# A change to a kernel

A Trainium2 kernel in raw Bass. Each change is traced through the code before it is run; then its result is given, and at the end why.

## The inputs

From the reference program:

~~~python
kernel_name = 'mk_recurrent_d1_jaxref_r4_da2846'
_drawn_inputs = setup_inputs
def setup_inputs(seed: int=0):
    np.random.seed(seed)
    _w = jnp.asarray
    def _L0_attn_setup():
        import jax, jax.numpy as jnp
        import numpy as np
        D_IN = 512
        D_OUT = 512
        NUM_HEADS = 16
        HEAD_DIM = D_OUT // NUM_HEADS
        BLOCK_SIZE = 512
        BATCH = 4
        key = jax.random.key(seed)
        k_x, k_q, k_k, k_v, k_o = jax.random.split(key, 5)
        scale = 1.0 / np.sqrt(D_IN)
        return {'x': jax.random.normal(k_x, (BATCH, BLOCK_SIZE, D_IN), dtype=jnp.float32), 'Wq': jax.random.normal(k_q, (D_OUT, D_IN), dtype=jnp.float32) * scale, 'Wk': jax.random.normal(k_k, (D_OUT, D_IN), dtype=jnp.float32) * scale, 'Wv': jax.random.normal(k_v, (D_OUT, D_IN), dtype=jnp.float32) * scale, 'Wo': jax.random.normal(k_o, (D_OUT, D_OUT), dtype=jnp.float32) * scale}
    _L0_attn_in = _L0_attn_setup()
    def _L0_ffn_setup():
        import jax, jax.numpy as jnp
        import numpy as np
        B, S, D, H = (4, 512, 512, 2048)
        def fwht(x):
            orig_shape = x.shape
            n = orig_shape[-1]
            x = x.reshape(-1, n)
            h = 1
            while h < n:
                xb = x.reshape(-1, n // (2 * h), 2, h)
                a = xb[:, :, 0, :]
                b = xb[:, :, 1, :]
                x = jnp.stack([a + b, a - b], axis=2).reshape(-1, n)
                h *= 2
            scale = jnp.asarray(1.0 / np.sqrt(n), dtype=x.dtype)
            return (x * scale).reshape(orig_shape)
        key = jax.random.key(seed)
        kx, k1, k2, k3 = jax.random.split(key, 4)
        x = jax.random.normal(kx, (B, S, D), dtype=jnp.float32)
        W1 = jax.random.normal(k1, (H, D), dtype=jnp.float32) * (1.0 / np.sqrt(D))
        W2 = jax.random.normal(k2, (D, H), dtype=jnp.float32) * (1.0 / np.sqrt(H))
        W3 = jax.random.normal(k3, (H, D), dtype=jnp.float32) * (1.0 / np.sqrt(D))
        return {'x': x, 'W1': W1, 'W2': W2, 'W3': W3}
    _L0_ffn_in = _L0_ffn_setup()
    _d = {'L0_attn_x': _L0_attn_in['x'], 'L0_attn_Wq': _L0_attn_in['Wq'], 'L0_attn_Wk': _L0_attn_in['Wk'], 'L0_attn_Wv': _L0_attn_in['Wv'], 'L0_attn_Wo': _L0_attn_in['Wo'], 'L0_ffn_W1': _L0_ffn_in['W1'], 'L0_ffn_W2': _L0_ffn_in['W2'], 'L0_ffn_W3': _L0_ffn_in['W3']}
    _x0 = _d['L0_attn_x']
    _d['L0_attn_x'] = jax.random.normal(jax.random.fold_in(jax.random.key(seed), 1), (2, 1024, 512), dtype=_x0.dtype)
    del _x0
    return _d
def setup_inputs(seed=0):
    import zlib
    import numpy as np
    out = dict(_drawn_inputs(seed))
    spreads = {}
    factors = {}
    for name, (base, spread) in spreads.items():
        noise = np.random.default_rng([zlib.crc32(name.encode()), seed]).standard_normal(out[name].shape)
        drawn = base * np.exp(spread * noise) if base else spread * noise
        out[name] = jnp.asarray(drawn.astype(out[name].dtype))
    for name, factor in factors.items():
        out[name] = (out[name] * factor).astype(out[name].dtype)
    return out
~~~

## The kernel

This version passes the check below. Parts that the changes do not touch are left out, as marked.

~~~python
import concourse.bass as bass
from concourse import mybir
from contextlib import ExitStack
F32 = mybir.dt.float32
F32R = mybir.dt.float32r
F16 = mybir.dt.float16
BF16 = mybir.dt.bfloat16
ALU = mybir.AluOpType
ACT = mybir.ActivationFunctionType
AX = mybir.AxisListType
P = 128
B, S, D = 2, 1024, 512
HID = 2048
NH, DH = 16, 32
KT = D // P
JT = HID // P
NT = S // P
W = 512
NC = S // W
TPC = W // P
# ... lines 21 to 23 left out
MASKED = -1e38
VC = 66
# ... lines 26 to 31 stand in the diff
NE, NP = 4, 8
SLOTS = NH * NS
# ... lines 34 to 39 left out
LOWEST = -3e38
COPY_AT = [7, 3]
# ... lines 42 to 48 stand in the diff
GMM = 3 * KT
FFN_ALL = NH * GROUPS * GMM
def ffn_upto(g):
    even, last = SLOTS - NS, SLOTS + 2
    if g < even:
        return FFN_PRE + (g + 1) * GROUPS * GMM // NS
    done = FFN_PRE + even * GROUPS * GMM // NS
    return min(FFN_ALL, done + (FFN_ALL - done) * (g + 1 - even) // (last + 1 - even))
# ... lines 57 to 63 stand in the diff
    with ctx:
        def sb(name, shape, dt, stack=ctx):
            return stack.enter_context(nc.sbuf_tensor(name, shape, dt))
# ... lines 67 to 70 left out
        ident = sb("ident", [P, P], F32)
        had_r = sb("had_r", [P, P], F32R)
        v_scale = sb("v_scale", [P, D], F32)
        v_unscale = sb("v_unscale", [P, KT], F32)
# ... lines 75 to 80 stand in the diff
        stats = sb("stats", [P, NT, 6], F32)
        mv = sb("mv", [P, NT, 2], F32)
# ... lines 83 to 90 left out
        with ExitStack() as r:
            qk_st = [sb(f"qk_st{i}", [P, 2, S], F32R, r) for i in (1, 2)]
        wo_hi = sb("wo_hi", [P, KT, D], F32R)
        wo_lo = sb("wo_lo", [P, KT, D], F32R)
# ... lines 95 to 112 stand in the diff
            p_hi = [sb(f"p_hi{i}", [P, W], F16, r) for i in range(NP)]
            p_lo = [sb(f"p_lo{i}", [P, W], F16, r) for i in range(NP)]
            gate_t = sb("gate_t", [P, W], F32, r)
            o_sb = [sb(f"o_sb{i}", [P, TPC, VN], F32, r) for i in range(NC)]
            rden = [sb(f"rden{i}", [P, TPC], F32, r) for i in range(NC)]
            qk_st.insert(0, sb("qk_st0", [P, 2, S], F32R, r))
# ... lines 119 to 129 stand in the diff
        SB = [bank("s0"), bank("s1")]
        M = bank("m", 2)
        X = bank("xs")
        O = bank("o")
# ... lines 134 to 138 left out
        split_hi, split_lo = sem("split_hi"), sem("split_lo")
# ... lines 140 to 143 left out
        proj_ps, proj_hi_done, proj_lo_done = (sem(n) for n in ("proj_ps", "proj_hi_done", "proj_lo_done"))
# ... lines 145 to 148 left out
        qk_stored = [sem(f"qk_stored{i}") for i in range(NB)]
        wht_loaded, wht_step, wht_stored = sem("wht_loaded"), sem("wht_step"), sem("wht_stored")
        ones_ready = sem("ones_ready")
# ... lines 152 to 154 left out
        scores_ps, exp_done, mask_done, p_hi_done, p_lo_done, pv_done = (
            sem(n) for n in ("scores_ps", "exp_done", "mask_done", "p_hi_done", "p_lo_done", "pv_done"))
        max_begun, mask_begun = sem("max_begun"), sem("mask_begun")
        o_copied, rden_done, sum_done, ctx_done = (
            sem(n) for n in ("o_copied", "rden_done", "sum_done", "ctx_done"))
        w13_in, w13_hi_done, w13_lo_done = sem("w13_in"), sem("w13_hi_done"), sem("w13_lo_done")
        ffn_ps, tanh_done, gate_done, hidden_done = (
# ... lines 162 to 169 stand in the diff
        h_hi_done = [sem(f"h_hi_done{i}") for i in range(2)]
# ... lines 171 to 178 left out
        NQ = 2 * KT
        def stage_no(b, i):
            return b * (NQ + JT) + i
        def split_no(b, i):
            return b * NQ + i
# ... lines 184 to 192 left out
        def end_phase(e, n):
            e.drain().then_inc(phase_done, 1)
            e.wait_ge(phase_done, ENGINES * n)
        QK_GROUPS = ([(c, m, o) for c in range(NC - 1) for m in range(2) for o in range(KT)]
                     + [(NC - 1, m, o) for o in range(KT) for m in range(2)])
        NQK = len(QK_GROUPS)
        NG = NQK + NT
# ... lines 200 to 206 stand in the diff
        def max_bank(t):
            return M[:].rearrange("p b w -> p (b w)") if t >= TPC else X[:, 0, :]
        def diagonal(s):
            c, k = STEPS[s]
            return k - c * TPC if k >= c * TPC else None
        def stacks_loaded(n):
# ... lines 213 to 221 stand in the diff
        def max_slots(j):
# ... lines 223 to 235 left out
        def _(sp):
            begin_at_one(sp, *y_stored)
            def load_weight(b, i):
                if i >= 3:
                    sp.wait_ge(split_lo, split_no(b, i) - 2)
# ... lines 241 to 254 left out
            def load_slab(s):
# ... lines 256 to 259 left out
            def store_slab(s):
# ... lines 261 to 267 stand in the diff
                    if i == KT + 1:
                        sp.dma_start(wv_raw[:], wv.rearrange("(k p) d -> p k d", p=P)).then_inc(wv_in, 16)
                if b == 0:
# ... lines 271 to 278 stand in the diff
                        step(slab)
                    if g == KT:
# ... lines 281 to 291 stand in the diff
                if b > 0:
# ... lines 293 to 298 left out
            def store_maxima(n):
                sp.wait_ge(m_lo_done, n + 1)
                for row, part in ((STACK, m_hi), (STACK + 1, m_lo)):
                    sp.dma_start(q_st[n % NH % 3][row:row + 1, :].rearrange("o (t p) -> o t p", p=P).bitcast(F32),
                                 part[:].bitcast(F32)).then_inc(m_in, 16)
            def heads(b):
                n0 = b * NH
                for j in range(NH):
                    n = n0 + j
                    if j + 2 < NH:
# ... lines 309 to 318 stand in the diff
                for half in range(2):
# ... lines 320 to 322 left out
                sp.wait_ge(p_lo_done, (n0 + NH) * NS)
                if b == 0:
                    sp.wait_ge(wht_stored, D // P * 16)
# ... lines 326 to 330 left out
            def tail(b):
                if b == 0:
                    for a in range(3, JT + 5):
# ... lines 334 to 336 left out
                        if a >= 5:
                            sp.wait_ge(g_lo_done, a - 4)
                            for part, src in ((0, g_hi), (1, g_lo)):
                                sp.dma_start(g_dram[part, :, a - 5, :].bitcast(F32),
# ... lines 341 to 346 stand in the diff
                    sp.dma_start(x_in[i][:], x[b, bass.ds(t * P, P), :]).then_inc(x_again[i], 16)
# ... lines 348 to 353 stand in the diff
                    sp.wait_ge(attn_ps, (b + 1) * NT)
# ... lines 355 to 365 left out
            load_slab(0)
# ... lines 367 to 377 stand in the diff
            pool.memset(causal[:], 0.0).then_inc(const_ready, 1)
            pool.wait_ge(const_ready, 2)
            pool.affine_select(out=ident[:], in_=ident[:], compare_op=ALU.not_equal, fill=1.0, base=0,
# ... lines 381 to 384 left out
            def slab_step(s, st, half, part):
                if s == D // P - 1:
                    src, dst = (wht_in[1], wht_in[0]) if st % 2 == 0 else (wht_in[0], wht_in[1])
                else:
                    src, dst = (wht_in[s % 2], wht_mid) if st % 2 == 0 else (wht_mid, wht_in[s % 2])
                h = 1 << st
                sv = src[:].rearrange("p (g two h) d -> p g two (h d)", two=2, h=h)
                dv = dst[:].rearrange("p (g two h) d -> p g two (h d)", two=2, h=h)
                n = JT // 2 // h
                if st == 0:
                    pool.wait_ge(wht_loaded, (s + 1) * 16)
                    if s == D // P - 1:
                        pool.wait_ge(wht_stored, s * 16)
                if s > 0 or st > 0:
                    pool.wait_ge(wht_step, s * 16 + st * 4)
                if n > 1:
                    at = (slice(None), slice(part * n // 2, (part + 1) * n // 2))
                    o, a, c = dv[at][:, :, half, :], sv[at][:, :, 0, :], sv[at][:, :, 1, :]
                else:
# ... lines 404 to 411 stand in the diff
            def mask(q):
                pool.wait_ge(exp_done, q + 1)
# ... lines 414 to 422 left out
            def combine(n, c):
                pool.wait_ge(o_copied, n * NC + c + 1)
                pool.tensor_tensor(o_sb[c][:, :, 0:DH], o_sb[c][:, :, 0:DH], o_sb[c][:, :, DH:2 * DH], ALU.add
                                   ).then_inc(sum_done, 1)
                pool.wait_ge(rden_done, n * NC + c + 1)
                pool.wait_ge(sum_done, n * NC + c + 1)
                j = n % NH
                pool.tensor_tensor(ctx_nat[:, c * TPC:(c + 1) * TPC, j * DH:(j + 1) * DH], o_sb[c][:, :, 0:DH],
                                   rden[c][:].unsqueeze(2).broadcast_to([P, TPC, DH]), ALU.mult
                                   ).then_inc(ctx_done, 1)
            def heads(b):
                for j in range(NH):
# ... lines 435 to 439 left out
                    if j + 1 < NH:
# ... lines 441 to 446 stand in the diff
                        mask(n * NS + s)
                        if b == 0 and 2 <= j < 10 and s >= NS - 2:
                            slab_step(D // P - 1, j // 2 - 1, j % 2, s - NS + 2)
                combine(b * NH + NH - 1, 1)
            for b in range(B):
                pool.memset(vparts[:, :, :, 2 * DH:VN], 1.0).then_inc(ones_ready, 1)
                if b == 0:
                    pool.memset(ones_r[:].bitcast(F32), 1.0).then_inc(ones_ready, 1)
                    pool.wait_ge(xn_done, NT)
                    transform_slab(0)
                    transform_slab(1)
# ... lines 458 to 468 stand in the diff
                k = stage_no(b, i)
                act.wait_ge(stage_in[k % 3], stage_count(k))
                act.activation(w_hi[i // KT][:, i % KT, :], stage[k % 3][:], ACT.Copy).then_inc(split_hi, 1)
            def split_wv(b, kt):
                act.wait_ge(wv_scaled, b * KT + kt + 1)
                act.activation(w_hi[2][:, kt, :], wv_raw[:, kt, :], ACT.Copy).then_inc(wv_hi_done, 1)
# ... lines 475 to 478 left out
            def project(b):
                def xt(t):
                    act.wait_ge(xt_ps, b * NT + t + 1)
                    act.activation(xt_hi[:, :, t * P:(t + 1) * P],
                                   SB[t % 2][:, 0, :].rearrange("p (k c) -> p k c", k=KT), ACT.Copy
                                   ).then_inc(xt_hi_done, 1)
# ... lines 485 to 491 stand in the diff
                    root(b, 0)
                for t in range(TPC):
# ... lines 494 to 508 left out
                if b == 0:
                    act.wait_ge(had_in, 16)
                    act.activation(had_r[:], had[:], ACT.Copy).then_inc(had_ready, 1)
                for t in range(NT):
                    g = NQK + t
                    act.wait_ge(proj_ps, b * NG + g + 1)
                    act.activation(vparts[:, t, :, 0:DH], group_bank(g).rearrange("p (h d) -> p h d", h=NH),
                                   ACT.Copy).then_inc(proj_hi_done, 1)
                    if t == MT_BEFORE - 1:
                        maxima_hi(b * NH)
            def exp(q):
# ... lines 520 to 523 left out
                act.activation(expd[q % NE][:, 0:end - need], SB[q % 2][:, 0, need - start:end - start],
                               ACT.Exp).then_inc(exp_done, 1)
            def probs_hi(q):
                n, s = divmod(q, NS)
                _, need, end = score_cols(*STEPS[s])
                act.wait_ge(exp_done, q + 1)
# ... lines 530 to 534 left out
            def copy_o(n, c):
                act.wait_ge(pv_done, n * NS + (NS if c else TPC))
# ... lines 537 to 539 left out
            def tanh(n, c):
                act.wait_ge(ffn_ps, n * GROUPS + 2 * c + 1)
                after(act, hidden_done, n * NC + c)
                act.activation(gate_t[:], F[0][:, 0, :], ACT.Tanh, scale=0.5).then_inc(tanh_done, 1)
            def w13_high(n):
                act.wait_ge(w13_in, (n + 1) * 16)
                after(act, ffn_ps, (n - 1) * GROUPS)
                act.activation(w13_hi[n % 2][:], w13[:], ACT.Copy).then_inc(w13_hi_done, 1)
            def wo_high(b, kt):
                if kt == 0:
                    act.wait_ge(scores_ps, (b * NH + NH - 2) * NS)
# ... lines 551 to 553 left out
            def maxima_hi(n):
                act.wait_ge(mt_ps, n + 1)
                after(act, m_in, n * 32)
                act.activation(m_hi[:], X[0:NT, 0, 0:P], ACT.Copy, scale=-1.0).then_inc(m_hi_done, 1)
# ... lines 558 to 563 stand in the diff
                        copy_o(n0 + j, 0)
                    if s == COPY_AT[1] and j > 0:
                        copy_o(n0 + j - 1, 1)
# ... lines 567 to 573 left out
                    if s == W13_AT and j + 1 < NH:
                        w13_high(n0 + j + 1)
                    if g in WO_PLAN:
# ... lines 577 to 582 stand in the diff
                        act.wait_ge(h_used[i], 1 + t + b * NT)
                        act.activation(h_hi[i][:], hidden[:, i * (JT // 2):(i + 1) * (JT // 2), bass.ds(t * P, P)],
                                       ACT.Copy).then_inc(h_hi_done[i], 1)
                def w2_high(a):
                    k = stage_no(0, NQ) + a
                    act.wait_ge(stage_in[k % 3], stage_count(k))
# ... lines 589 to 604 stand in the diff
                            for a in (2 * t, 2 * t + 1):
                                act.wait_ge(had_ps, a + 1)
                                act.activation(g_hi[:, a, :], F[a % 2][:, 0, :], ACT.Copy, scale=W2_SCALE
# ... lines 608 to 617 stand in the diff
                    act.activation(y[i][:], F[i][:, 0, :], ACT.Tanh, scale=0.5).then_inc(silu_t, 1)
# ... lines 619 to 626 left out
                gate(NT // 2 - 1, 0)
# ... lines 628 to 638 stand in the diff
            def split_weight(b, i):
                k = stage_no(b, i)
                dve.wait_ge(split_hi, split_no(b, i) + 1)
                hi, lo = w_hi[i // KT], w_lo[i // KT]
                dve.tensor_tensor(lo[:, i % KT, :], stage[k % 3][:], hi[:, i % KT, :].bitcast(F32),
                                  ALU.subtract).then_inc(split_lo, 1)
# ... lines 645 to 700 left out
            def project(b):
# ... lines 702 to 706 left out
                def qk(g):
                    dve.wait_ge(proj_hi_done, b * NG + g + 1)
                    ps, hi = group_bank(g), qk_hi[g % NB][:].bitcast(F32)
                    dve.scalar_tensor_tensor(qk_lo[g % NB][:], ps, SCALE if QK_GROUPS[g][1] == 0 else 1.0, hi,
                                             ALU.mult, ALU.subtract).then_inc(proj_lo_done, 1)
# ... lines 712 to 725 left out
                for g in range(TPC, NQK):
# ... lines 727 to 740 left out
                            scale_wv(b, kt)
# ... lines 742 to 749 stand in the diff
                        maxima(b * NH, r)
                    g = NQK + t
# ... lines 752 to 757 stand in the diff
                t = MAX_ORDER[r]
# ... lines 759 to 764 left out
            def maxima_lo(n):
                dve.wait_ge(m_hi_done, n + 1)
                dve.scalar_tensor_tensor(m_lo[:], X[0:NT, 0, 0:P], -1.0, m_hi[:].bitcast(F32), ALU.mult,
                                         ALU.subtract).then_inc(m_lo_done, 1)
            def probs_lo(q):
                _, need, end = score_cols(*STEPS[q % NS])
                dve.wait_ge(p_hi_done, q + 1)
                dve.tensor_tensor(p_lo[q % NP][:, 0:end - need], expd[q % NE][:, 0:end - need],
                                  p_hi[q % NP][:, 0:end - need], ALU.subtract).then_inc(p_lo_done, 1)
            def wo_low(b, kt):
                if kt == 0:
                    dve.wait_ge(scores_ps, (b * NH + NH - 1) * NS)
# ... lines 777 to 780 left out
            def denominators(n, c):
                dve.wait_ge(o_copied, n * NC + c + 1)
                dve.reciprocal(rden[c][:], o_sb[c][:, :, 2 * DH]).then_inc(rden_done, 1)
            def gate(n, c):
                dve.wait_ge(tanh_done, n * NC + c + 1)
                dve.scalar_tensor_tensor(gate_t[:], gate_t[:], 1.0, F[0][:, 0, :], ALU.add, ALU.mult
                                         ).then_inc(gate_done, 1)
            def hide(n, c):
                dve.wait_ge(gate_done, n * NC + c + 1)
                dve.wait_ge(ffn_ps, n * GROUPS + 2 * c + 2)
                if n == 3 * KT and c == 0:
                    dve.wait_ge(wht_stored, D // P * 16)
                dve.tensor_tensor(hidden[:, n % NH:n % NH + 1, c * W:(c + 1) * W], gate_t[:].unsqueeze(1),
                                  F[1][:], ALU.mult).then_inc(hidden_done, 1)
            def heads(b):
                n0 = b * NH
                for g in range(SLOTS + DRAIN):
# ... lines 798 to 806 left out
                    for jf, c, m in GROUP_PLAN.get(g - 1, []):
                        if m == 0:
                            gate(n0 + jf, c)
                        else:
                            hide(n0 + jf, c)
                    if g - 1 in WO_PLAN:
# ... lines 813 to 818 stand in the diff
                        dve.wait_ge(h_hi_done[i], t + (b * NT + 1))
                        dve.tensor_tensor(h_lo[i][:],
                                          hidden[:, i * (JT // 2):(i + 1) * (JT // 2), bass.ds(t * P, P)],
                                          h_hi[i][:].bitcast(F32), ALU.subtract).then_inc(h_lo_done[i], 1)
                def w2_low(a):
# ... lines 824 to 826 left out
                        dve.wait_ge(had_ps, a - 1)
# ... lines 828 to 839 stand in the diff
                        for a in (2 * t, 2 * t + 1):
# ... lines 841 to 859 left out
                dve.wait_ge(attn_done, (b + 1) * NT)
# ... lines 861 to 872 left out
                finish(NT // 2 - 1, 1)
# ... lines 874 to 884 stand in the diff
            def three(o, a_hi, a_lo, b_hi, b_lo, first, last):
# ... lines 886 to 888 left out
            def transpose_xn(b, t):
# ... lines 890 to 892 left out
                for kt in range(KT):
                    mm = pe.transpose(SB[t % 2][:, 0, kt * P:(kt + 1) * P], xb[:, t, kt * P:(kt + 1) * P],
                                      ident[:])
                mm.then_inc(xt_ps, 1)
            def project(b):
                def group(g):
                    if g >= 4:
                        pe.wait_ge(proj_lo_done, b * NG + g - 3)
                    o = group_bank(g)
                    if g < NQK:
                        c, m, r = QK_GROUPS[g]
                        pe.wait_ge(xt_lo_done, b * NT + (c + 1) * TPC)
                        pe.wait_ge(split_lo, split_no(b, (m + 1) * KT))
# ... lines 906 to 908 left out
                    for kt in range(KT):
# ... lines 910 to 915 left out
                        mm = three(o, *a, *v, kt == 0, kt == KT - 1)
# ... lines 917 to 943 left out
            def transpose_v_scale():
                pe.wait_ge(v_scale_step, 3)
                for kt in range(KT):
                    mm = pe.transpose(M[:, 1, kt * P:(kt + 1) * P], v_scale[:, kt * P:(kt + 1) * P], ident[:])
                mm.then_inc(unscale_ps, 1)
            def maxima(n, r):
# ... lines 950 to 957 left out
                for at in range(0, end, W):
                    width = min(W, max(end - at, 2 * P))
                    mm = pe.matmul(max_bank(t)[:, at:at + width], q[0:STACK, t * P:(t + 1) * P],
                                   k[0:STACK, at:at + width], start=True, stop=True)
                mm.then_inc(max_ps, 1)
            def transpose_maxima(n):
                pe.wait_ge(max_done, (n + 1) * NT)
                pe.transpose(X[0:NT, 0, 0:P], mx[n % 2][:], ident[:]).then_inc(mt_ps, 1)
            def scores(q):
# ... lines 967 to 972 left out
                pe.matmul(SB[q % 2][:, 0, 0:end - start], k_st[n % NH % 3][0:STACK + 2, k * P:(k + 1) * P],
                          q_st[n % NH % 3][0:STACK + 2, start:end], start=True, stop=True).then_inc(scores_ps, 1)
            def context(q):
# ... lines 976 to 981 stand in the diff
                v = vparts[:, k, n % NH, 0:VN]
                for t in range(need // P, end // P):
# ... lines 984 to 987 left out
                    mm = pe.matmul(o, p_lo[q % NP][:, at:at + P], v, start=False, stop=t == k,
                                   skip_group_check=True)
                mm.then_inc(pv_done, 1)
            def ffn(n, first, end):
                for i in range(first, end):
# ... lines 993 to 1001 left out
                    mm = pe.matmul(F[m][:, 0, :], w, v, start=k == 0, stop=k == GMM - 1)
                    if k == GMM - 1:
                        mm.then_inc(ffn_ps, 1)
# ... lines 1005 to 1010 stand in the diff
                    at = ffn_upto(g - 1)
# ... lines 1012 to 1018 left out
                    if g % 4 == 2 and 4 <= g < SLOTS + 4:
                        for q in range(g - 6, g - 2):
# ... lines 1021 to 1037 stand in the diff
                    pe.matmul(F[a % 2][:, 0, :], had_r[:], w2_hi[a % 2], start=True, stop=False)
                    pe.matmul(F[a % 2][:, 0, :], had_r[:], w2_lo[a % 2], start=False, stop=True
                              ).then_inc(had_ps, 1)
                def attention_out(t):
                    if t == 0:
                        pe.wait_ge(wo_lo_done, (b + 1) * KT)
                    pe.wait_ge(ct_lo_done, b * NT + t + 1)
                    if t >= 2:
                        pe.wait_ge(attn_done, b * NT + t - 1)
                    for kt in range(KT):
# ... lines 1048 to 1061 stand in the diff
                    for h in range(2):
                        pe.wait_ge(h_lo_done[h], t + (b * NT + 1))
                        for k in range(JT // 2):
                            j = h * (JT // 2) + k
                            mm = three(F[i][:, 0, :], h_hi[h][:, k, :], h_lo[h][:, k, :], g_hi[:, j, :],
                                       g_lo[:, j, :], j == 0, j == JT - 1)
                        mm.then_inc(h_used[h], 1)
                if b == 0:
                    pe.wait_ge(g_lo_done, JT)
# ... lines 1071 to 1076 left out
                    for t in range(2):
                        transpose_xn(b + 1, t)
# ... lines 1079 to 1089 stand in the diff
    from concourse.bass_utils import run_bass_kernel_spmd
    def tiles(w):
# ... lines 1092 to 1113 left out
~~~

## The check

Each version is built for the chip and then run in the instruction-level simulator with its race detector on. The run must end, and the outputs must be finite and agree with the reference within bounds. A version can fail by a data race, a semaphore race, a deadlock, NaN or inf, wrong values, a read of memory that it has not written, or a refusal by the build. The simulator fills memory that was never written with NaN and refuses most reads of bytes that still belong to an earlier tile. The race detector takes semaphore waits and drains, with what follows from them, as order. Queue order serves between TensorE's matmuls and transposes, except in the row-tile case below; on another engine it does not order a compute instruction's write after an earlier compute instruction's read, whatever the distance. It also counts as data races, when nothing orders them, two engines on one PSUM bank and 32-partition quadrant, reads included; two matmuls from different row tiles of one tiling mode into one bank and quadrant; and two Pool instructions in which different Q7 cores both read or both write the same 16 partitions, the cores being counted from each operand's start partition. A wait on an engine's compute instruction covers its earlier compute instructions. Most reads of SBUF or PSUM bytes last written under another tensor's name are refused, padding included.

## Change 1, to the kernel above

~~~diff
--- before.py
+++ after.py
@@ -26,6 +26,7 @@
 VN = 2 * DH + 1
 STACK = 3 * DH
 STACK_LOADS = 3 * 16
+QK_STORES = 2 * 16
 STEPS = [(c, k) for c in range(NC) for k in range(TPC * (c + 1))]
 NS = len(STEPS)
 MAX_ORDER = [7, 0, 6, 1, 5, 2, 4, 3]
@@ -42,7 +43,7 @@
 W13_AT = 2
 WO_AT = [0, 1, 12, 13]
 WV_AT = {9: (0, 1), 10: (2, 3)}
-MAX_BEFORE = {0: [0], 1: [1, 2], 2: [3, 4], 3: [5], 4: [6], 5: [7]}
+MAX_BEFORE = {1: [0], 2: [1, 2], 3: [3, 4], 4: [5, 6], 5: [7]}
 MT_BEFORE = 7
 NB = 4
 GROUPS = 4
@@ -57,7 +58,7 @@
 def ffn_slot(i):
     return next(g for g in range(-1, SLOTS + DRAIN) if ffn_upto(g) > i)
 def build(nc, x, wq, wk, wv, wo, w1w3, w2, hadamard, out):
-    stacks = nc.dram_tensor("qk_stacks", [2, 3, D, S], F32R, kind="Internal").ap()
+    qk_parts = nc.dram_tensor("qk_parts", [4, D, S], F32R, kind="Internal").ap()
     w2b_dram = nc.dram_tensor("w2_butterflied", [JT, P, D], F32, kind="Internal").ap()
     g_dram = nc.dram_tensor("w2_transformed", [2, P, JT, D], F32R, kind="Internal").ap()
     ctx = ExitStack()
@@ -75,6 +76,7 @@
         causal = sb("causal", [P, S], BF16)
         with ExitStack() as r:
             wv_raw = sb("wv_raw", [P, KT, D], F32, r)
+            wht_mid = sb("wht_mid", [P, JT, P], F32, r)
         ctx_nat = sb("ctx_nat", [P, NT, D], F32)
         w13 = sb("w13", [P, 2, D], F32)
         stage = [sb(f"stage{i}", [P, D], F32) for i in range(3)]
@@ -95,18 +97,17 @@
         with ExitStack() as r:
             xt_hi = sb("xt_hi", [P, KT, S], F32R, r)
             xt_lo = sb("xt_lo", [P, KT, S], F32R, r)
+            w13_hi0 = sb("w13_hi0", [P, 2, D], F32R, r)
+            w13_lo0 = sb("w13_lo0", [P, 2, D], F32R, r)
             vparts = sb("vparts", [P, NT, NH, VC], F16, r)
             mx = [sb(f"mx{i}", [P, NT], F32, r) for i in range(2)]
             m_hi = sb("m_hi", [NT, P], F32R, r)
             m_lo = sb("m_lo", [NT, P], F32R, r)
-            w13_hi0 = sb("w13_hi0", [P, 2, D], F32R, r)
-            w13_lo0 = sb("w13_lo0", [P, 2, D], F32R, r)
             with ExitStack() as q:
                 qk_hi = [sb(f"qk_hi{i}", [P, W], F32R, q) for i in range(NB)]
                 qk_lo = [sb(f"qk_lo{i}", [P, W], F32R, q) for i in range(NB)]
                 ones_r = sb("ones_r", [P, P], F32R, q)
                 had = sb("had", [P, P], F32, q)
-                wht_mid = sb("wht_mid", [P, JT, P], F32, q)
             w13_hi = [w13_hi0, sb("w13_hi1", [P, 2, D], F32R, r)]
             w13_lo = [w13_lo0, sb("w13_lo1", [P, 2, D], F32R, r)]
             expd = [*stage, sb("expd3", [P, W], F32, r)]
@@ -119,11 +120,11 @@
         q_st = [t[:, 0, :] for t in qk_st]
         k_st = [t[:, 1, :] for t in qk_st]
         g_hi = sb("g_hi", [P, JT, D], F32R)
+        ct_hi = [sb(f"ct_hi{i}", [P, KT, P], F32R) for i in range(2)]
+        ct_lo = [sb(f"ct_lo{i}", [P, KT, P], F32R) for i in range(2)]
         g_lo = sb("g_lo", [P, JT, D], F32R)
         h_hi = [sb(f"h_hi{i}", [P, JT // 2, P], F32R) for i in range(2)]
-        h_lo = [sb(f"h_lo{i}", [P, JT // 2, P], F32R) for i in range(2)]
-        ct_hi = [sb(f"ct_hi{i}", [P, KT, P], F32R) for i in range(2)]
-        ct_lo = [sb(f"ct_lo{i}", [P, KT, P], F32R) for i in range(2)]
+        h_lo = [sb(f"h_lo{i}", [P, JT // 2, P], F32R) for i in (1, 0)][::-1]
         x_in = [sb(f"x_in{i}", [P, D], F32) for i in range(2)]
         y = [sb(f"y{i}", [P, D], F32) for i in range(2)]
         F = [bank("f0"), bank("f1")]
@@ -162,8 +163,8 @@
             sem(n) for n in ("ffn_ps", "tanh_done", "gate_done", "hidden_done"))
         ct_ps, ct_hi_done, ct_lo_done, attn_ps, attn_done = (
             sem(n) for n in ("ct_ps", "ct_hi_done", "ct_lo_done", "attn_ps", "attn_done"))
-        w2_hi, w2_lo = ([v[1][:].rearrange("p k c -> p (k c)")[:, i * D:(i + 1) * D] for i in range(2)]
-                        for v in (h_hi, h_lo))
+        w2_hi, w2_lo = ([v[:].rearrange("p k c -> p (k c)")[:, i * D:(i + 1) * D] for i in range(2)]
+                        for v in (h_hi[1], h_lo[1]))
         had_ready, w2_hi_done, w2_lo_done = sem("had_ready"), sem("w2_hi_done"), sem("w2_lo_done")
         had_ps, g_hi_done, g_lo_done, g_stored, g_in = (
             sem(n) for n in ("had_ps", "g_hi_done", "g_lo_done", "g_stored", "g_in"))
@@ -200,7 +201,7 @@
         FIRST_HEAD_GROUP = NQK - 2 * KT + 1
         FIRST_STACK = FIRST_HEAD_GROUP + 2
         def group_bank(g):
-            return (F[0], F[1], O, X if g < NQK else SB[0])[g % 4][:, 0, :]
+            return (F[0], F[1], O if g < NQK else SB[0], X if g < NQK else O)[g % 4][:, 0, :]
         def score_cols(c, k):
             need, end = max(c * W, k * P), (c + 1) * W
             return min(need, end - 2 * P), need, end
@@ -213,9 +214,9 @@
             b, j = divmod(n, NH)
             return (b * len(range(j % 3, NH, 3)) + j // 3 + 1) * STACK_LOADS
         def load_stack(sp, n):
-            for part in range(3):
+            for part, of in enumerate((slice(0, 3, 2), slice(0, 4, 3), slice(1, 3))):
                 sp.dma_start(qk_st[n % NH % 3][part * DH:(part + 1) * DH].bitcast(F32),
-                             stacks[:, part, n % NH * DH:(n % NH + 1) * DH, :].rearrange("w d s -> d w s").bitcast(F32)
+                             qk_parts[of, n % NH * DH:(n % NH + 1) * DH, :].rearrange("w d s -> d w s").bitcast(F32)
                              ).then_inc(stack_in[n % NH % 3], 16)
         def masks_before(n, s):
             return n * NT + sum(diagonal(i) is not None for i in range(s))
@@ -261,7 +262,7 @@
                 sp.wait_ge(wht_step, (s + 1) * 16)
                 sp.dma_start(w2b_dram[:, :, s * P:(s + 1) * P].rearrange("a p d -> p a d"), wht_in[s % 2][:]
                              ).then_inc(wht_stored, 16)
-            SLABS = {9: (store_slab, 0), 11: (load_slab, 2), 15: (store_slab, 1)}
+            SLABS = {9: (store_slab, 0), 12: (load_slab, 2), 15: (store_slab, 1)}
             def project(b):
                 for i in range(3, NQ):
                     load_weight(b, i)
@@ -271,8 +272,8 @@
                     load_slab(1)
                 for g, (c, m, o) in enumerate(QK_GROUPS):
                     sp.wait_ge(proj_lo_done, b * NG + g + 1)
-                    for part, src in enumerate((qk_hi, qk_lo, qk_hi) if m else (qk_hi, qk_hi, qk_lo)):
-                        sp.dma_start(stacks[m, part, o * P:(o + 1) * P, c * W:(c + 1) * W].bitcast(F32),
+                    for part, src in enumerate((qk_hi, qk_lo)):
+                        sp.dma_start(qk_parts[2 * m + part, o * P:(o + 1) * P, c * W:(c + 1) * W].bitcast(F32),
                                      src[g % NB][:].bitcast(F32)).then_inc(qk_stored[g % NB], 16)
                     if b == 0 and g in SLABS:
                         step, slab = SLABS[g]
@@ -281,11 +282,11 @@
                         load_w13(b * NH)
                     if g == FIRST_STACK:
                         for i in range(NB):
-                            sp.wait_ge(qk_stored[i], (b * (NQK // NB) + (FIRST_HEAD_GROUP - i) // NB + 1) * 48)
+                            sp.wait_ge(qk_stored[i], (b * (NQK // NB) + (FIRST_HEAD_GROUP - i) // NB + 1) * QK_STORES)
                         load_stack(sp, b * NH)
                         load_stack(sp, b * NH + 1)
                 for i in range(NB):
-                    sp.wait_ge(qk_stored[i], (b + 1) * (NQK // NB) * 48)
+                    sp.wait_ge(qk_stored[i], (b + 1) * (NQK // NB) * QK_STORES)
                 load_w13(b * NH + 1)
                 if b == 0:
                     load_slab(3)
@@ -309,10 +310,10 @@
                         after(sp, scores_ps, n * NS)
                         load_stack(sp, n + 2)
                         load_w13(n + 2)
+                    if j + 1 < NH:
+                        store_maxima(n + 1)
                     if b == 0 and j == 0:
                         store_slab(2)
-                    if j + 1 < NH:
-                        store_maxima(n + 1)
                     if b == 0 and j == 10:
                         store_slab(D // P - 1)
                 sp.wait_ge(w13_lo_done, 4 * (n0 + NH))
@@ -341,6 +342,7 @@
                                              src[:, a - 5, :].bitcast(F32)).then_inc(g_stored, 16)
                 else:
                     sp.wait_ge(g_stored, 2 * JT * 16)
+                    sp.wait_ge(pv_done, B * NH * NS)
                     for part, dst in ((0, g_hi), (1, g_lo)):
                         sp.dma_start(dst[:].bitcast(F32), g_dram[part].bitcast(F32)).then_inc(g_in, 16)
                 def load_x(t, i):
@@ -348,6 +350,7 @@
                 def store_y(tp, i):
                     sp.wait_ge(y_done[i], tp + (b * NT // 2 + 1))
                     sp.dma_start(out[b, bass.ds((tp * 2 + i) * P, P), :], y[i][:]).then_inc(y_stored[i], 16)
+                sp.wait_ge(ctx_done, (b + 1) * NH * NC)
                 load_x(0, 0)
                 load_x(1, 1)
                 if b + 1 < B:
@@ -367,11 +370,9 @@
             sp.dma_start(had[:], hadamard).then_inc(had_in, 16)
             for b in range(B):
                 project(b)
-                end_phase(sp, 3 * b + 1)
                 heads(b)
-                end_phase(sp, 3 * b + 2)
                 tail(b)
-                end_phase(sp, 3 * b + 3)
+                end_phase(sp, b + 1)
         @block.gpsimd
         def _(pool):
             pool.memset(ident[:], 0.0).then_inc(const_ready, 1)
@@ -404,8 +405,8 @@
                     at = slice(part * h * P // 2, (part + 1) * h * P // 2)
                     o, a, c = dv[:, :, half, at], sv[:, :, 0, at], sv[:, :, 1, at]
                 pool.tensor_tensor(o, a, c, ALU.subtract if half else ALU.add).then_inc(wht_step, 1)
-            def transform_slab(s):
-                for st in range(4):
+            def transform_slab(s, stages=4):
+                for st in range(stages):
                     for half in range(2):
                         for part in range(2):
                             slab_step(s, st, half, part)
@@ -441,6 +442,8 @@
                         for piece in range(4):
                             pool.wait_ge(exp_done, n * NS + 4 + piece)
                             w13_low(n + 1, piece)
+                            if n == 0:
+                                slab_step(2, 3, piece // 2, piece % 2)
                     mask(n * NS + 2 * TPC)
                     combine(n, 0)
                     for s in range(2 * TPC + 1, NS):
@@ -458,11 +461,9 @@
                 for piece in range(4):
                     w13_low(b * NH, piece)
                 if b == 0:
-                    transform_slab(2)
-                end_phase(pool, 3 * b + 1)
+                    transform_slab(2, 3)
                 heads(b)
-                end_phase(pool, 3 * b + 2)
-                end_phase(pool, 3 * b + 3)
+                end_phase(pool, b + 1)
         @block.scalar
         def _(act):
             def split_weight(b, i):
@@ -485,7 +486,7 @@
                 def qk(g):
                     act.wait_ge(proj_ps, b * NG + g + 1)
                     if b > 0 or g >= NB:
-                        act.wait_ge(qk_stored[g % NB], (b * NQK + g) // NB * 48)
+                        act.wait_ge(qk_stored[g % NB], (b * NQK + g) // NB * QK_STORES)
                     act.activation(qk_hi[g % NB][:], group_bank(g), ACT.Copy,
                                    scale=SCALE if QK_GROUPS[g][1] == 0 else 1.0).then_inc(proj_hi_done, 1)
                 if b == 0:
@@ -558,6 +559,9 @@
             def heads(b):
                 n0 = b * NH
                 act.preload_act_table(ACT.Exp)
+                act.wait_ge(split_lo, split_no(b, NQ))
+                for i in range(NB):
+                    act.wait_ge(qk_stored[i], (b + 1) * (NQK // NB) * QK_STORES)
                 for g in range(SLOTS + DRAIN):
                     j, s = divmod(g, NS)
                     if s == COPY_AT[0] and j < NH:
@@ -577,6 +581,14 @@
                         wo_high(b, WO_PLAN[g])
                     if g - 1 in MT_PLAN:
                         maxima_hi(n0 + MT_PLAN[g - 1])
+                    if g >= SLOTS + 2 and g - SLOTS - 2 < 2:
+                        ct_high(b, g - SLOTS - 2)
+            def ct_high(b, t):
+                act.wait_ge(ct_ps, b * NT + t + 1)
+                if t >= 2:
+                    act.wait_ge(attn_ps, b * NT + t - 1)
+                act.activation(ct_hi[t % 2][:], SB[t % 2][:, 0, :].rearrange("p (k c) -> p k c", k=KT),
+                               ACT.Copy).then_inc(ct_hi_done, 1)
             def tail(b):
                 def hidden_hi(t, halves=(0, 1)):
                     for i in halves:
@@ -589,16 +601,19 @@
                     if a >= 2:
                         act.wait_ge(had_ps, a - 1)
                     act.activation(w2_hi[a % 2], stage[k % 3][:], ACT.Copy).then_inc(w2_hi_done, 1)
-                if b == 0:
+                def attn_copy(t):
+                    act.wait_ge(attn_ps, b * NT + t + 1)
+                    act.activation(ctx_nat[:, t, :], M[:, t % 2, :], ACT.Copy).then_inc(attn_done, 1)
+                if b == 0:
+                    act.wait_ge(pv_done, NH * NS)
                     w2_high(0)
                     w2_high(1)
-                for t in range(NT + 1):
+                for t in range(NT):
+                    if t >= 1:
+                        attn_copy(t - 1)
                     if t < NT:
-                        act.wait_ge(ct_ps, b * NT + t + 1)
-                        if t >= 2:
-                            act.wait_ge(attn_ps, b * NT + t - 1)
-                        act.activation(ct_hi[t % 2][:], SB[t % 2][:, 0, :].rearrange("p (k c) -> p k c", k=KT),
-                                       ACT.Copy).then_inc(ct_hi_done, 1)
+                        if t + 2 < NT:
+                            ct_high(b, t + 2)
                         if t == NT - 1:
                             hidden_hi(0, (0,))
                         if b == 0:
@@ -608,10 +623,7 @@
                                                ).then_inc(g_hi_done, 1)
                                 if a + 2 < JT:
                                     w2_high(a + 2)
-                    if t >= 1:
-                        act.wait_ge(attn_ps, b * NT + t)
-                        act.activation(ctx_nat[:, t - 1, :], M[:, (t - 1) % 2, :], ACT.Copy
-                                       ).then_inc(attn_done, 1)
+                attn_copy(NT - 1)
                 def gate(tp, i):
                     act.wait_ge(h_used[1], 1 + tp * 2 + (i + 1 + b * NT))
                     act.wait_ge(y_stored[i], 1 + (tp + b * NT // 2) * 16)
@@ -628,11 +640,9 @@
                 gate(NT // 2 - 1, 1)
             for b in range(B):
                 project(b)
-                end_phase(act, 3 * b + 1)
                 heads(b)
-                end_phase(act, 3 * b + 2)
                 tail(b)
-                end_phase(act, 3 * b + 3)
+                end_phase(act, b + 1)
         @block.vector
         def _(dve):
             begin_at_one(dve, *silu_a)
@@ -742,8 +752,6 @@
                     if g - 2 in WV_AT:
                         for kt in WV_AT[g - 2]:
                             split_wv(b, kt)
-                    if g >= NQK - 3:
-                        dve.memset(k_st[g - (NQK - 3)][STACK:STACK + 2, :].bitcast(F32), 1.0).then_inc(ones_ready, 1)
                 for t in range(NT):
                     heads_of = lambda v: v.rearrange("p (h d) -> p h d", h=NH)
                     for r in MAX_BEFORE.get(t, []):
@@ -752,6 +760,8 @@
                     dve.wait_ge(proj_hi_done, b * NG + g + 1)
                     dve.tensor_tensor(vparts[:, t, :, DH:2 * DH], heads_of(group_bank(g)), vparts[:, t, :, 0:DH],
                                       ALU.subtract).then_inc(proj_lo_done, 1)
+                    if 3 <= t < 6:
+                        dve.memset(k_st[t - 3][STACK:STACK + 2, :].bitcast(F32), 1.0).then_inc(ones_ready, 1)
                     if t == MT_BEFORE - 1:
                         maxima_lo(b * NH)
             def maxima(n, r):
@@ -813,6 +823,12 @@
                         wo_low(b, WO_PLAN[g - 1])
                     if g - 1 in MT_PLAN:
                         maxima_lo(n0 + MT_PLAN[g - 1])
+                    if g >= SLOTS + 2 and g - SLOTS - 2 < 2:
+                        ct_low(b, g - SLOTS - 2)
+            def ct_low(b, t):
+                dve.wait_ge(ct_hi_done, b * NT + t + 1)
+                dve.tensor_tensor(ct_lo[t % 2][:], SB[t % 2][:, 0, :].rearrange("p (k c) -> p k c", k=KT),
+                                  ct_hi[t % 2][:].bitcast(F32), ALU.subtract).then_inc(ct_lo_done, 1)
             def tail(b):
                 def hidden_lo(t, halves=(0, 1)):
                     for i in halves:
@@ -828,12 +844,12 @@
                     dve.tensor_tensor(w2_lo[a % 2], stage[k % 3][:], w2_hi[a % 2].bitcast(F32), ALU.subtract
                                       ).then_inc(w2_lo_done, 1)
                 if b == 0:
+                    dve.wait_ge(hidden_done, NH * NC)
                     w2_low(0)
                     w2_low(1)
                 for t in range(NT):
-                    dve.wait_ge(ct_hi_done, b * NT + t + 1)
-                    dve.tensor_tensor(ct_lo[t % 2][:], SB[t % 2][:, 0, :].rearrange("p (k c) -> p k c", k=KT),
-                                      ct_hi[t % 2][:].bitcast(F32), ALU.subtract).then_inc(ct_lo_done, 1)
+                    if t + 2 < NT:
+                        ct_low(b, t + 2)
                     if t == NT - 1:
                         hidden_lo(0, (0,))
                     if b == 0:
@@ -874,11 +890,9 @@
             dve.wait_ge(const_ready, 4)
             for b in range(B):
                 project(b)
-                end_phase(dve, 3 * b + 1)
                 heads(b)
-                end_phase(dve, 3 * b + 2)
                 tail(b)
-                end_phase(dve, 3 * b + 3)
+                end_phase(dve, b + 1)
         @block.tensor
         def _(pe):
             begin_at_one(pe, *h_used)
@@ -976,6 +990,8 @@
                 n, s = divmod(q, NS)
                 c, k = STEPS[s]
                 _, need, end = score_cols(c, k)
+                if s == 0 and n % NH == 0:
+                    pe.wait_ge(proj_lo_done, (n // NH + 1) * NG)
                 if k == 0:
                     after(pe, o_copied, n * NC + c)
                 pe.wait_ge(p_lo_done, q + 1)
@@ -1005,6 +1021,7 @@
             def heads(b):
                 n0 = b * NH
                 pe.wait_ge(ones_ready, 4 * (b + 1) + 1)
+                pe.wait_ge(proj_lo_done, (b + 1) * NG - 1)
                 for g in range(SLOTS + DRAIN):
                     if g < SLOTS:
                         scores(n0 * NS + g)
@@ -1021,17 +1038,25 @@
                             context(n0 * NS + q)
                     if g in MT_PLAN:
                         transpose_maxima(n0 + MT_PLAN[g])
+                    if g == SLOTS + 1:
+                        pe.wait_ge(ctx_done, (n0 + NH - 1) * NC + 1)
+                        pe.wait_ge(exp_done, (n0 + NH) * NS)
+                        for t in range(2):
+                            transpose_ctx(b, t)
+            def transpose_ctx(b, t):
+                if t >= 2:
+                    pe.wait_ge(ct_lo_done, b * NT + t - 1)
+                if t == TPC:
+                    pe.wait_ge(ctx_done, (b + 1) * NH * NC)
+                for kt in range(KT):
+                    mm = pe.transpose(SB[t % 2][:, 0, kt * P:(kt + 1) * P],
+                                      ctx_nat[:, t, kt * P:(kt + 1) * P], ident[:])
+                mm.then_inc(ct_ps, 1)
             def tail(b):
-                def transpose(t):
-                    if t >= 2:
-                        pe.wait_ge(ct_lo_done, b * NT + t - 1)
-                    for kt in range(KT):
-                        mm = pe.transpose(SB[t % 2][:, 0, kt * P:(kt + 1) * P],
-                                          ctx_nat[:, t, kt * P:(kt + 1) * P], ident[:])
-                    mm.then_inc(ct_ps, 1)
                 def hadamard_128(a):
                     if a == 0:
                         pe.wait_ge(had_ready, 1)
+                        pe.wait_ge(hidden_done, NH * NC)
                     pe.wait_ge(w2_lo_done, a + 1)
                     if a >= 2:
                         pe.wait_ge(g_lo_done, a - 1)
@@ -1048,14 +1073,13 @@
                         mm = three(M[:, t % 2, :], ct_hi[t % 2][:, kt, :], ct_lo[t % 2][:, kt, :],
                                    wo_hi[:, kt, :], wo_lo[:, kt, :], kt == 0, kt == KT - 1)
                     mm.then_inc(attn_ps, 1)
-                transpose(0)
                 for t in range(NT):
-                    if t + 1 < NT:
-                        transpose(t + 1)
+                    attention_out(t)
+                    if t + 2 < NT:
+                        transpose_ctx(b, t + 2)
                     if b == 0:
                         hadamard_128(2 * t)
                         hadamard_128(2 * t + 1)
-                    attention_out(t)
                 def down(tp, i):
                     t = tp * 2 + i
                     pe.wait_ge(silu_a[i], 1 + tp + b * NT // 2)
@@ -1079,11 +1103,9 @@
             pe.wait_ge(const_ready, 4)
             for b in range(B):
                 project(b)
-                end_phase(pe, 3 * b + 1)
                 heads(b)
-                end_phase(pe, 3 * b + 2)
                 tail(b)
-                end_phase(pe, 3 * b + 3)
+                end_phase(pe, b + 1)
 def kernel(L0_attn_x, L0_attn_Wq, L0_attn_Wk, L0_attn_Wv, L0_attn_Wo, L0_ffn_W1, L0_ffn_W2, L0_ffn_W3):
     import numpy as np
     import concourse.bacc as bacc
~~~

### Trace

1. Diff, in order.
 - `QK_STORES` = 32; `MAX_BEFORE` starts at 1; DRAM `stacks` becomes `qk_parts` [4, D, S].
 - `wht_mid` moves beside `wv_raw`; `w13_hi0`/`w13_lo0` go before `vparts`; `ct_hi`/`ct_lo` go between `g_hi` and `g_lo`; `h_lo[1]` is allocated before `h_lo[0]`.
 - `group_bank`: V groups use F0, F1, SB0, O.
 - `load_stack` slices; slab 2 loads at g=12; two stores per group; `store_slab(2)` follows `store_maxima`.
 - SP tail gains waits on `pv_done` and `ctx_done`; the project and heads phases go on all engines.
 - Pool defers slab 2 stage 3 into head 0.
 - ACT and DVE get `ct_high`/`ct_low` in the drain slots and new tail waits; the k_st memsets move to t=3..5.
 - PE gets `proj_lo_done` waits, early `transpose_ctx`, and a reordered tail.

2. DRAM contents. Parts 0..3 are q_hi, q_lo, k_hi, k_lo (`2 * m + part`). The slices pick (0,2), (0,3), (1,2): hi·hi, hi·lo, lo·hi, the three products the old stacks held. Each load is [32, 2, 1024] on both sides.

3. `qk_stored` counts. At g=11, i=0 and i=1 wait for 3·32, i=2 and i=3 for 2·32. Can the store of g=10 fill the count for g=6? ACT writes `qk_hi[2]` for g=10 only after `qk_stored[2]` reaches 10//4·32 = 64, and SP stores it after `proj_lo_done`, so no.

4. PSUM in project. Group 18 (SB0) waits for 15 finished groups and group 19 (O) for 16; O's earlier user is 14. The xt copies out of SB0 precede through `xt_lo_done`. Group 22 is SB0, 23 is O. Heads waits `(b + 1) * NG - 1` = 23 groups, covering SB0, F0 and F1; the first `context` waits 24, covering O. X stays free of V groups; the lines ordering maxima after group 15 are left out and not altered.

5. SBUF offsets from the start of the second region, in bytes: xt 0–32768, w13_hi0 –36864, w13_lo0 –40960, vparts –57856, mx/m –58944. The project subset: qk_hi 58944–67136, qk_lo –75328, ones_r –75840, had –76352. Over it: w13_hi1 58944–63040, w13_lo1 –67136, expd3 –69184, p_hi –77376, p_lo –85568, gate_t –87616, o_sb –89712, rden –89776, qk_st0 –97984. Tail: g_hi 0–32768, ct –40960, g_lo –73728, h_hi0 –77824, h_hi1 –81920, h_lo1 –86016, h_lo0 –90112, x_in –94208, y –98304. The total does not grow.

6. Project to heads without a barrier. expd3, p_hi and w13_hi1 lie over qk_hi/qk_lo, which DMAs read; ACT now waits for all `qk_stored` first, and stage reuse by `split_lo` at 8(b+1). Pool's `w13_low(1)` follows `exp_done`, hence those waits. ACT read `had`, then writes p_hi6 over it; `probs_hi` waits ACT's own `exp_done`, which covers the read. p_hi7 and p_lo no longer lie over `wht_mid`.

7. Does `ctx_nat` overwrite live `wht_mid`? ctx_nat is 16384 bytes; wv_raw takes the first 8192, wht_mid the rest, which is t=4..7, written in the heads only by `combine(n, 1)`. Slab 2 stage 3 reads wht_mid on Pool in head 0, before `combine(0, 0)`. Queue order alone would not do, but each combine waits `sum_done`, an increment of a later Pool add, which covers the slab reads.

8. Butterfly counts. Stage 3 of slab 2 waits 2·16+3·4 = 44, exactly the increments of slabs 0, 1 and three stages; its four steps give 48, which `store_slab(2)` waits for. Slab 3 waits `wht_stored` 48 at j=2. `store_maxima(1)` ahead of that store needs only head 1's maxima, whose stack was already loaded, so no cycle.

9. Ones. Batch 0 increments `ones_ready` 2+3 = 5, batch 1 four more; heads waits 4(b+1)+1. The memsets touch rows 96–97, not the loaded rows 0–95.

10. Early transposes. PE at slot 193 waits `ctx_done` 31 (through `combine(15, 0)`) and `exp_done` 192. The PV for slots 180–183 is issued at g=186, `copy_o(15, 0)` at slot 187, so neither needs a later PE slot. SB0 and SB1 are drained by `exp`. Is DRAIN long enough for `ct_high(b, 1)` at 195? Its definition is left out, but `copy_o(15, 1)` sits at j=16, s=3, which is also 195, so the loop reaches it.

11. ct over w13_hi0/lo0: the even buffer's last head is 14. `ffn_upto` has passed 720 matmuls by about slot 180, and `ct_ps` comes later on PE. DVE's `ct_low` follows `ct_hi_done`.

12. Tail, batch 0. w2_hi (h_hi1, 77824–81920) lies only in p_lo: ACT waits `pv_done` 192. w2_lo (81920–86016) spans p_lo and gate_t: DVE waits `hidden_done` 32. F reuse: PE waits the same. g_hi and g_lo are written after `had_ps`, behind every PE read of xt, vparts, w13 and p_hi; m_hi/m_lo were sent out before the last scores.

13. Tail, batch 1. No Hadamard step runs, so what orders `hidden_hi` after DVE's `hide`? ACT at t=7 has waited `attn_ps` for t=6, PE there waited `ct_lo_done` 7, and DVE issued that after all hides: closed. g reload waits `pv_done` 384; by the printed order the context loop is last in slot 194, after that slot's FFN work. x_in over qk_st0 waits all `ctx_done`, which implies all scores.

14. Tail progress. PE: out(0), transpose(2) with `ct_lo_done` 1, had(0), had(1), out(1) with `ct_lo_done` 2, transpose(3), had(2). ACT `ct_high(2)` needs `ct_ps` 3 and `attn_ps` 1; `ct_high(3)` needs `attn_ps` 2, from out(1). had(2) needs `w2_lo_done` 3, given by DVE at t=0. Middle, t=4: out(4) needs `attn_done` 3, copied by ACT at t=3. Last: out(7) needs `ct_lo_done` 8, made at t=5. t=4 waits all `ctx_done` before reading the second half. No cycle.

15. Barriers left: every engine calls `end_phase` once per batch with b+1, so counts agree. Next-batch writes over ct and ctx_nat stay behind it.

16. Weighing. No fault was met. The riskiest new access is `combine(0, 1)` writing over `wht_mid`, closed by the `sum_done` wait; next is `hidden_hi` in batch 1, closed through `ct_lo_done`. Remaining doubt sits in unseen waits of maxima and load_w13. The forecast is a pass.

Verdict before the run: it passes the check (chance of passing: 77 in 100).

### Result

The version passed the check.

## Why change 1 passed

A near version failed with a data race:

~~~text
RaceCondition: Single-core race (core 0)
WRITE(h_lo0) without proper synchronization with prior op READ(h_lo0) which is PE instruction #2806, but this WRITE is only synchronized with PE instructions through #2792.
Prior Instruction I-12243 :  PE Matmult out=[dt.float32@f0_set:[[512, 128], [1, 512]]] in=[dt.float32r@h_lo0_set:[[1024, 128], [1, 512]], dt.float32r@had_r_set:[[128, 128], [1, 128]]] start_tensor_calc=False stop_tensor_calc=True tile_size=(128, 128) tile_position=(0, 0)  update:S[had_ps]++1
[cut]
~~~

From that version to this one (the hunks that bear on the fault; 3 others are left out):

~~~diff
--- before.py
+++ after.py
@@ -125,5 +125,5 @@
         g_lo = sb("g_lo", [P, JT, D], F32R)
         h_hi = [sb(f"h_hi{i}", [P, JT // 2, P], F32R) for i in range(2)]
-        h_lo = [sb(f"h_lo{i}", [P, JT // 2, P], F32R) for i in range(2)]
+        h_lo = [sb(f"h_lo{i}", [P, JT // 2, P], F32R) for i in (1, 0)][::-1]
         x_in = [sb(f"x_in{i}", [P, D], F32) for i in range(2)]
         y = [sb(f"y{i}", [P, D], F32) for i in range(2)]
@@ -165,5 +165,5 @@
             sem(n) for n in ("ct_ps", "ct_hi_done", "ct_lo_done", "attn_ps", "attn_done"))
         w2_hi, w2_lo = ([v[:].rearrange("p k c -> p (k c)")[:, i * D:(i + 1) * D] for i in range(2)]
-                        for v in (h_hi[1], h_lo[0]))
+                        for v in (h_hi[1], h_lo[1]))
         had_ready, w2_hi_done, w2_lo_done = sem("had_ready"), sem("w2_hi_done"), sem("w2_lo_done")
         had_ps, g_hi_done, g_lo_done, g_stored, g_in = (
~~~

The easiest break is half-buffer reuse late in the batch-0 tail. At `t == NT - 1` the call `hidden_lo(0, (0,))` fills `h_lo[0]`, while TensorE may still have Hadamard steps 14 and 15 to run.

The near version kept `w2_lo` in `h_lo[0]`. Its message names a Hadamard read of `h_lo0` into `f0`, hence an even step. The write was ordered through #2792, the read is #2806. By the printed order, step 13's last matmul is followed by `attention_out(7)` and the two matmuls of step 14. With twelve matmuls in the former (the body of `three` is left out) that is exactly 14, so step 14 is very likely.

Here `for v in (h_hi[1], h_lo[1])` moves `w2_lo` to the half that is refilled later. ACT's `t == NT - 1` call takes only half 0. ACT then waits `had_ps` up to 16 before any later write of `h_hi[1]`, and DVE writes `h_lo[1]` only after `h_hi_done[1]`. The reversed allocation puts `h_lo1` at bytes 81920–86016, over `p_lo` and `gate_t`. DVE's new `hidden_done` wait covers `gate_t`; ACT's new `pv_done` wait covers `p_lo` once `w2_low` waits for `w2_hi`, a wait that is not among the printed lines.

The deciding rule comes from the message: a write needs synchronization with an earlier read on another engine.

On a chip. No chip run of this version is shown, and a pass in the simulator leaves that open.

The trace in hindsight. Step 12's overlap with `p_lo` and `gate_t` recounts correctly, and with the layout in step 5 it explains the allocation order. Steps 7, 10, 13 and 14 close real risks with printed waits. The trace missed the near version's hazard: step 12 checks the first write of `w2_lo` but never asks what orders the refill of `h_lo` after the last Hadamard reads.

Step 14's "given by DVE at t=0" rests on left-out lines, and the slot named in step 11 depends on a left-out `FFN_PRE`. The pass settles, for the simulator, the doubt in step 16 about "unseen waits of maxima and load_w13".

To carry over. When scratch operands share a buffer that a later stage refills half by half, check that the half refilled first is not the one the last matmuls still read, and find the wait that orders that refill after them.
